# A change to a kernel

A Trainium2 kernel in Tile for eight cores. Each change is traced through the code before it is run; then its result is given, and at the end why.

## The inputs

From the reference program:

~~~python
kernel_name = 'mk_decoder_preln_d1_seqx_r4_251c52'
~~~

The reference program's inputs, by name, type and shape, before any split over the cores:

~~~text
x: bfloat16 [4, 1024, 256]
ctx_1024: bfloat16 [4, 77, 256]
L0_attn_qkv_w: bfloat16 [768, 256]
L0_attn_qkv_b: bfloat16 [768]
L0_attn_proj_w: bfloat16 [256, 256]
L0_attn_proj_b: bfloat16 [256]
L0_xattn_Wk: bfloat16 [256, 256]
L0_xattn_Wv: bfloat16 [256, 256]
L0_xattn_bv: bfloat16 [256]
L0_xattn_Wq: bfloat16 [256, 256]
L0_xattn_bq: bfloat16 [256]
L0_xattn_Wo: bfloat16 [256, 256]
L0_xattn_bo: bfloat16 [256]
L0_ffn_norm_weight: bfloat16 [256]
L0_ffn_router_w: bfloat16 [8, 256]
L0_ffn_router_b: bfloat16 [8]
L0_ffn_fc1_w: bfloat16 [8, 1024, 256]
L0_ffn_fc1_b: bfloat16 [8, 1024]
L0_ffn_fc2_w: bfloat16 [8, 256, 1024]
L0_ffn_fc2_b: bfloat16 [8, 256]
~~~

## The kernel

This version passes the check below. Parts that the changes do not touch are left out, as marked.

~~~python
import numpy as np
import ml_dtypes
import concourse.bass as bass
import concourse.tile as tile
from contextlib import ExitStack
from concourse import mybir
F32 = mybir.dt.float32
BF = mybir.dt.bfloat16
FH = mybir.dt.float16
AF = mybir.ActivationFunctionType
OP = mybir.AluOpType
AX = mybir.AxisListType
GROUPS = [list(range(8))]
CAP = 96
SHIFT = 64.0
NIT = 5
T1 = [-32.0, -24.0, -16.0, -12.0, -9.0, -7.0, -6.0, -5.0, -4.25, -3.5, -3.0, -2.5, -2.0, -1.5, -1.0, -0.5]
XW = 266
def input_shard_spec():
    b = ("core_a", "core_b")
    e = ("core_a", "core_b", "hbm")
    return {
        "x": (b, None, None),
        "ctx_1024": (b, None, None),
        "L0_ffn_fc1_w": (e, None, None),
        "L0_ffn_fc2_w": (e, None, None),
    }
def _tables():
# ... lines 29 to 36 left out
    oth = np.concatenate([p * 4 + t for t in range(4)])
    res = []
    for half in range(2):
        a, b = half * 512 + own, (1 - half) * 512 + oth
        res.append(np.concatenate([np.tile(m[i].T, (8, 1)) for i in (a, b) for m in (cos, sin)], 1))
    return np.ascontiguousarray(np.stack(res).astype(np.float16))
def _u16(a, dt):
    return np.ascontiguousarray(np.asarray(a).astype(dt)).view(np.uint16)
def _body(tc, ins, out, shared, safe, flag):
# ... lines 46 to 49 left out
    NCE, NCL = ce_d.shape[1], cl_d.shape[1]
    with ExitStack() as es:
        cpool = es.enter_context(tc.sbuf_pool(name="consts", bufs=1))
# ... lines 53 to 58 left out
        def bank3(name, shape, dt):
            return pp.tile(shape, dt, name=name, tag="S")
        def bank1(name, shape, dt, tag):
            return pq.tile(shape, dt, name=name, tag=tag)
        cet = cpool.tile([128, NCE], BF, name="cet")
        nc.scalar.dma_start(out=cet[:], in_=ce_d[:, :])
        x_sb = cpool.tile([128, 8, 256], BF, name="x_sb")
        xo = x_d[0, bass.ds(half * 512, 512), :].rearrange("(a S t) d -> S a (t d)", a=16, S=8)
        nc.sync.dma_start(out=x_sb[:, 0:4, :].rearrange("p t d -> p (t d)"), in_=xo)
        wq_sb = cpool.tile([128, 6, 256], BF, name="wq_sb", tag="tH")
        nc.sync.dma_start(out=wq_sb[:], in_=ins["L0_attn_qkv_w"][:, :].rearrange("(i p) d -> p i d", p=128))
        tab = cpool.tile([128, 4, 512], FH, name="tab")
# ... lines 71 to 74 left out
        qkb = cpool.tile([4, 128], BF, name="qkb")
        nc.sync.dma_start(out=qkb[:], in_=qb[0:512].rearrange("(i p) -> i p", p=128))
        nc.sync.dma_start(out=tab[:, 2:4, :], in_=tab_d[bass.ds(half, 1), :, 1024:2048].rearrange("h p c -> p (h c)"))
        I_bf, P_bf, I_h = cet[:, 0:128], cet[:, 128:256], cet[:, 256:384].bitcast(FH)
        mem_ = cet[:, 384:388].bitcast(F32)
        ME, MO = mem_[:, 0:1], mem_[:, 1:2]
        vrow = cpool.tile([4, 4, 32], BF, name="vrow")
        nc.gpsimd.memset(vrow[:], 0.0)
        for hh in range(2):
            nc.sync.dma_start(out=vrow[2 * hh:2 * hh + 2, :, 0:16],
                              in_=qb[512 + 128 * hh:640 + 128 * hh].rearrange("(j q d) -> q j d", j=4, q=2))
        wp_sb = cpool.tile([128, 2, 256], BF, name="wp_sb")
        nc.sync.dma_start(out=wp_sb[:], in_=ins["L0_attn_proj_w"][:, :].rearrange("(i p) d -> p i d", p=128))
        pb_b = cpool.tile([128, 256], BF, name="pb_b")
        nc.sync.dma_start(out=pb_b[:], in_=ins["L0_attn_proj_b"][:].unsqueeze(0).to_broadcast([128, 256]))
        w1_sb = cpool.tile([128, 8, 256], BF, name="w1_sb", tag="tC")
        nc.sync.dma_start(out=w1_sb[:], in_=ins["L0_ffn_fc1_w"][0, :, :].rearrange("(i p) d -> p i d", p=128))
        w2_sb = cpool.tile([128, 2, 1024], BF, name="w2_sb", tag="tD")
        nc.sync.dma_start(out=w2_sb[:], in_=ins["L0_ffn_fc2_w"][0, :, :].rearrange("(i p) d -> p i d", p=128))
        clt = cpool.tile([128, NCL], BF, name="clt")
# ... lines 95 to 97 left out
        IOTA = clt[:, 384:384 + CAP].bitcast(FH)
        o = 384 + CAP
        MTH, MTHN = clt[:, o:o + 16].bitcast(FH), clt[:, o + 16:o + 32].bitcast(FH)
        clf = clt[:, o + 32:].bitcast(F32)
        THR0, OFF1, CK = clf[:, 0:1], clf[:, 1:2], clf[:, 2:1 + NIT]
        STROW = clf[:, 1 + NIT:1 + NIT + 16 * (NIT + 1)]
        I_f = clf[:, 1 + NIT + 16 * (NIT + 1):1 + NIT + 16 * (NIT + 1) + 128]
        ctx_sb = cpool.tile([77, 256], BF, name="ctx_sb")
        nc.sync.dma_start(out=ctx_sb[:], in_=ins["ctx_1024"][0, :, :])
        xw = {}
        for n in ("Wk", "Wv", "Wq", "Wo"):
            xw[n] = cpool.tile([128, 2, 257], BF, name="x" + n)
            nc.sync.dma_start(out=xw[n][:, :, 0:256], in_=ins["L0_xattn_" + n][:, :].rearrange("(i p) d -> p i d", p=128))
        xrow = cpool.tile([2, 2, 128], BF, name="xrow")
        nc.sync.dma_start(out=xrow[0:1], in_=ins["L0_xattn_bq"][:].unsqueeze(0).rearrange("a (i p) -> a i p", p=128))
        nc.sync.dma_start(out=xrow[1:2], in_=ins["L0_xattn_bv"][:].unsqueeze(0).rearrange("a (i p) -> a i p", p=128))
        bo_row = cpool.tile([1, 256], BF, name="bo_row")
        nc.sync.dma_start(out=bo_row[:], in_=ins["L0_xattn_bo"][:].unsqueeze(0))
        nw_row = cpool.tile([2, 128], BF, name="nw_row")
        nc.sync.dma_start(out=nw_row[:], in_=ins["L0_ffn_norm_weight"][:].rearrange("(i p) -> i p", p=128))
        rw_sb = cpool.tile([8, 256], BF, name="rw_sb")
        nc.sync.dma_start(out=rw_sb[:], in_=ins["L0_ffn_router_w"][:, :])
        nw8 = cpool.tile([8, 256], BF, name="nw8")
        nc.sync.dma_start(out=nw8[:], in_=ins["L0_ffn_norm_weight"][:].unsqueeze(0).to_broadcast([8, 256]))
        rb_b = cpool.tile([128, 8], BF, name="rb_b")
        nc.sync.dma_start(out=rb_b[:], in_=ins["L0_ffn_router_b"][:].unsqueeze(0).to_broadcast([128, 8]))
        b1_sb = cpool.tile([64, 128], BF, name="b1_sb")
        nc.sync.dma_start(out=b1_sb[:], in_=ins["L0_ffn_fc1_b"][:, :].rearrange("e (f p) -> (e f) p", p=128))
        b2_sb = cpool.tile([8, 256], BF, name="b2_sb")
        nc.sync.dma_start(out=b2_sb[:], in_=ins["L0_ffn_fc2_b"][:, :])
        vaug = cpool.tile([128, 8, 16, 32], BF, name="vaug", tag="tG")
        nc.gpsimd.memset(vaug[:, :, :, 17:32], 0.0)
        nc.gpsimd.memset(vaug[:, :, :, 16:17], 1.0)
        wpad = cpool.tile([128, 2, 4, 4, 32], BF, name="wpad")
        nc.gpsimd.memset(wpad[:], 0.0)
        anorm = []
        for i in range(2):
            a = cpool.tile([128, 8, 32], BF, name=f"an{i}")
            nc.gpsimd.memset(a[:], 0.0)
            anorm.append(a)
        zrow = cpool.tile([1, 512], BF, name="zrow")
        nc.gpsimd.memset(zrow[:], 0.0)
        epsb = cpool.tile([128, 2], F32, name="epsb")
# ... lines 141 to 145 left out
        warm = cpool.tile([128, 512], BF, name="warm")
        nc.vector.memset(warm[:], 0.0)
        wps = bank1("warmps", [128, 512], F32, "O")
        for _ in range(9):
            nc.tensor.matmul(wps[:], lhsT=warm[:, 0:128], rhs=warm[:], start=True, stop=True)
        WT = cpool.tile([128, 2, 768], BF, name="WT")
        WR = cpool.tile([128, 2, 512], BF, name="WR")
        pw = bank3("pwA", [128, 4, 2, 128], BF)
        for i, ci in enumerate((0, 2)):
            for dh in range(2):
                nc.tensor.transpose(pw[:, i, dh, :], wq_sb[:, ci, dh * 128:(dh + 1) * 128], I_bf)
                nc.tensor.transpose(pw[:, 2 + i, dh, :], wq_sb[:, ci, dh * 128:(dh + 1) * 128], P_bf)
        for i, ci in enumerate((0, 2)):
            nc.scalar.copy(WT[:, :, ci * 128:(ci + 1) * 128], pw[:, i, :, :])
            nc.scalar.copy(WR[:, :, ci * 128:(ci + 1) * 128], pw[:, 2 + i, :, :])
        pv_ = bank1("pwV", [128, 2, 256], BF, "M")
        for dh in range(2):
            for i in range(2):
                nc.tensor.transpose(pv_[:, dh, i * 128:(i + 1) * 128], wq_sb[:, 4 + i, dh * 128:(dh + 1) * 128], I_bf)
        nc.scalar.copy(WT[:, :, 512:768], pv_[:])
        def side_wt1():
            p = bank1("pwB", [128, 4, 2, 128], BF, "M")
            for i, ci in enumerate((1, 3)):
                for dh in range(2):
                    nc.tensor.transpose(p[:, i, dh, :], wq_sb[:, ci, dh * 128:(dh + 1) * 128], I_bf)
                    nc.tensor.transpose(p[:, 2 + i, dh, :], wq_sb[:, ci, dh * 128:(dh + 1) * 128], P_bf)
            for i, ci in enumerate((1, 3)):
                nc.vector.tensor_copy(WT[:, :, ci * 128:(ci + 1) * 128], p[:, i, :, :])
                nc.vector.tensor_copy(WR[:, :, ci * 128:(ci + 1) * 128], p[:, 2 + i, :, :])
        pb_ = bank1("pbias", [128, 8], F32, "O")
        nc.tensor.matmul(pb_[:, 0:4], lhsT=qkb[:], rhs=I_bf[0:4, 0:4], start=True, stop=True)
        bcol = cpool.tile([128, 8], F32, name="bcol")
        bcb = cpool.tile([128, 4], BF, name="bcb")
# ... lines 179 to 182 left out
        xh = cpool.tile([128, 8, 256], FH, name="xh", tag="tA")
        xT = [cpool.tile([128, 2, 512], FH, name=f"xT{hb}", tag=f"tB{hb}") for hb in range(2)]
        def ln_stats(src, dst):
            st = wpool.tile([128, 6], F32, name="bnst")
            nc.vector.bn_stats(out=st[:], in_=src)
            nc.vector.bn_aggr(out=dst, in_=st[:])
        def ln1_norm(hb):
            mv = cpool.tile([128, 4, 2], F32, name=f"mv{hb}")
            rs = cpool.tile([128, 4], F32, name=f"rs{hb}")
            for i in range(4):
                ln_stats(x_sb[:, 4 * hb + i, :], mv[:, i, :])
            nc.scalar.activation(rs[:], mv[:, :, 1], AF.Ln, bias=EPS1)
            nc.scalar.activation(rs[:], rs[:], AF.Exp, scale=-0.5)
            for i in range(4):
                nc.vector.tensor_scalar(out=xh[:, 4 * hb + i, :], in0=x_sb[:, 4 * hb + i, :], scalar1=mv[:, i, 0:1],
                                        scalar2=rs[:, i:i + 1], op0=OP.subtract, op1=OP.mult)
        def ln1_t(hb):
            if hb == 0:
                pt = bank3("pxt", [128, 2, 512], FH)
            else:
                pt = bank1("pxt1", [128, 2, 512], FH, "O")
            for i in range(4):
                for dh in range(2):
                    nc.tensor.transpose(pt[:, dh, i * 128:(i + 1) * 128], xh[:, 4 * hb + i, dh * 128:(dh + 1) * 128], I_h)
            nc.scalar.copy(xT[hb][:, 0, :], pt[:, 0, :])
            (nc.vector if hb == 0 else nc.scalar).tensor_copy(xT[hb][:, 1, :], pt[:, 1, :]) if hb == 0 else nc.scalar.copy(xT[hb][:, 1, :], pt[:, 1, :])
        Qm = {}
        KT = {}
        rst = {}
        def rope_a(which, hh, ti, tag="M"):
            col, bi = (0, hh) if which == "q" else (256, 2 + hh)
            c0 = col + 128 * hh
            a = bank1("pa", [128, 512], F32, tag)
            for dh in range(2):
                nc.tensor.matmul(a[:], lhsT=WT[:, dh, c0:c0 + 128], rhs=xT[ti][:, dh, :], start=(dh == 0), stop=(dh == 1))
            t1 = wpool.tile([128, 512], FH, name="t1")
            nc.vector.scalar_tensor_tensor(out=t1[:], in0=a[:], scalar=bcol[:, bi:bi + 1], in1=tab[:, 2 * ti, :], op0=OP.add, op1=OP.mult)
            rst[which, hh, ti] = t1
        def rope_b(which, hh, ti, early=False, tag="M"):
            col, bi = (0, hh) if which == "q" else (256, 2 + hh)
            c0 = col + 128 * hh
            t1 = rst[which, hh, ti]
            r = bank1("pr2", [128, 512], F32, tag)
            for dh in range(2):
                nc.tensor.matmul(r[:], lhsT=WR[:, dh, c0:c0 + 128], rhs=xT[ti][:, dh, :], start=(dh == 0), stop=(dh == 1))
            t2 = wpool.tile([128, 512], FH, name="t2")
            if early:
                rb = wpool.tile([128, 512], FH, name="rb")
                nc.scalar.activation(rb[:], r[:], AF.Identity, bias=bcol[:, 4 + bi:5 + bi])
                nc.vector.tensor_tensor(out=t2[:], in0=rb[:], in1=tab[:, 2 * ti + 1, :], op=OP.mult)
            else:
                nc.vector.scalar_tensor_tensor(out=t2[:], in0=r[:], scalar=bcol[:, 4 + bi:5 + bi], in1=tab[:, 2 * ti + 1, :], op0=OP.add, op1=OP.mult)
            if which == "q":
                qr = wpool.tile([128, 512], FH, name="qr")
                nc.vector.tensor_tensor(out=qr[:], in0=t1[:], in1=t2[:], op=OP.add)
                for par in range(2):
                    q = cpool.tile([128, 512], FH, name=f"q{hh}{par}", tag=f"tQ{hh}{par}")
                    (nc.vector if par == 0 else nc.gpsimd).tensor_scalar(out=q[:], in0=qr[:], scalar1=(ME if par == 0 else MO), scalar2=None, op0=OP.mult)
                    Qm[(hh, par)] = q
            else:
                k = cpool.tile([128, 512], FH, name=f"k{hh}{ti}", tag=f"tK{hh}{ti}")
                nc.vector.tensor_tensor(out=k[:], in0=t1[:], in1=t2[:], op=OP.add)
                KT[(hh, ti)] = k
        def proj_v(kt2, eng, tag="M"):
            pv = bank1("pv", [128, 2, 256], F32, tag)
            for k in range(2):
                kt = kt2 * 2 + k
                for dh in range(2):
                    nc.tensor.matmul(pv[:, k, :], lhsT=xT[kt // 4][:, dh, (kt % 4) * 128:(kt % 4 + 1) * 128], rhs=WT[:, dh, 512:768],
                                     start=(dh == 0), stop=(dh == 1))
            dst, src = vaug[:, kt2 * 2:kt2 * 2 + 2, :, 0:16], pv[:].rearrange("p k (h d) -> p k h d", d=16)
            if eng is nc.scalar:
                nc.scalar.copy(dst, src)
            else:
                nc.vector.tensor_copy(dst, src)
        ln1_norm(0)
        ln1_t(0)
        rope_a("q", 0, 0, "M")
        rope_b("q", 0, 0, True, "O")
        rope_a("k", 0, 0, "M")
        rope_b("k", 0, 0, True, "O")
        ln1_norm(1)
        AT = [[cpool.tile([128, 256], BF, name=f"AT{qc}{qd}") for qd in range(4)] for qc in range(2)]
        rall = [cpool.tile([128, 4, 8], F32, name=f"rall{qc}") for qc in range(2)]
        units = [(qc, hh, par, kp, j) for qc in range(2) for hh in range(2) for par in range(2) for kp in range(4) for j in range(4)]
        groups = [units[i:i + 3] for i in range(0, len(units), 3)]
        stiles = {}
        ohalf = [None]
        def emit_s(g):
            s = bank3("s", [128, 3, 2, 256], F32)
            for k in range(2):
                for u, (qc, hh, par, kp, j) in enumerate(groups[g]):
                    kt = 2 * kp + k
                    nc.tensor.matmul(s[:, u, k, :], lhsT=KT[(hh, kt // 4)][32 * j:32 * j + 32, (kt % 4) * 128:(kt % 4 + 1) * 128],
                                     rhs=Qm[(hh, par)][32 * j:32 * j + 32, qc * 256:(qc + 1) * 256], start=True, stop=not safe)
                    if safe:
                        h = 8 * hh + 2 * j + par
                        nc.tensor.matmul(s[:, u, k, :], lhsT=I_bf[0:16, h:h + 1].to_broadcast([16, 128]), rhs=negm[:, qc * 256:(qc + 1) * 256],
                                         start=False, stop=True)
            stiles[g] = s
        def row_maxima():
            mx = cpool.tile([128, 4, 16], F32, name="rowmax")
            for hh in range(2):
                for par in range(2):
                    for j in range(4):
                        for qt in range(4):
                            p = bank3("prm", [128, 2, 512], F32)
                            for ti in range(2):
                                nc.tensor.matmul(p[:, ti, :], lhsT=Qm[(hh, par)][32 * j:32 * j + 32, qt * 128:(qt + 1) * 128],
                                                 rhs=KT[(hh, ti)][32 * j:32 * j + 32, :], start=True, stop=True)
                            h = 8 * hh + 2 * j + par
                            nc.vector.tensor_reduce(out=mx[:, qt, h:h + 1], in_=p[:].rearrange("p a b -> p (a b)"), axis=AX.X, op=OP.max)
            nmx = cpool.tile([128, 4, 16], BF, name="nrowmax")
            nc.vector.tensor_scalar(out=nmx[:], in0=mx[:], scalar1=-1.0, scalar2=None, op0=OP.mult)
            p = bank1("pnm", [16, 512], BF, "M")
            for qt in range(4):
                nc.tensor.transpose(p[:, qt * 128:(qt + 1) * 128], nmx[:, qt, :], I_bf)
            res = cpool.tile([16, 512], BF, name="negm")
            nc.vector.tensor_copy(res[:], p[:])
            return res
        def emit_pv(g, e):
            done = []
            for k in range(2):
                for u, (qc, hh, par, kp, j) in enumerate(groups[g]):
                    kt = 2 * kp + k
                    qd = 2 * hh + par
                    if ohalf[0] is None:
                        ohalf[0] = bank1("o", [128, 2, 256], F32, "O")
                    h = 8 * hh + 2 * j + par
                    nc.tensor.matmul(ohalf[0][32 * j:32 * j + 32, qd % 2, :], lhsT=vaug[:, kt, h, :], rhs=e[:, u, k, :],
                                     start=(kt == 0), stop=(kt == 7))
                    if kt == 7 and j == 3:
                        done.append((qc, qd))
            for qc, qd in done:
                finish_quad(qc, qd)
        def finish_quad(qc, qd):
            ot = wpool.tile([128, 8, 32], F32, name="ot")
            nc.vector.transpose(ot[:].rearrange("p a b -> p (a b)"), ohalf[0][:, qd % 2, :])
            rr = rall[qc][:, qd, :]
            nc.vector.reciprocal(rr, ot[:, :, 16])
            an = anorm[qd % 2]
            nc.vector.tensor_tensor(out=an[:, :, 0:16], in0=ot[:, :, 0:16], in1=rr.unsqueeze(2).to_broadcast([128, 8, 16]), op=OP.mult)
            nc.vector.transpose(AT[qc][qd][:], an[:].rearrange("p a b -> p (a b)"))
        WPT = cpool.tile([128, 4, 256], BF, name="WPT")
        G = cpool.tile([128, 2, 77], FH, name="G")
        Growb = cpool.tile([128, 77], F32, name="Growb")
        VO = cpool.tile([77, 256], FH, name="VO")
        def side_wp0():
            for f in range(2):
                for qd in range(4):
                    hh, par = qd // 2, qd % 2
                    src = wp_sb[:, f, 128 * hh:128 * hh + 128].rearrange("p (j q d) -> p j q d", q=2, d=16)[:, :, par, :]
                    nc.gpsimd.tensor_copy(wpad[:, f, qd, :, 0:16], src)
        def side_wp1(f):
            p = bank1("pwp", [128, 4, 128], BF, "M")
            for qd in range(4):
                nc.tensor.transpose(p[:, qd, :], wpad[:, f, qd, :, :].rearrange("p a b -> p (a b)"), I_bf)
            nc.vector.tensor_copy(WPT[:, :, f * 128:(f + 1) * 128], p[:])
        xst = {}
        def side_x012():
            p = bank1("px0", [128, 1024], BF, "M")
            for i in range(2):
                nc.tensor.transpose(p[:, 2 * i:2 * i + 2], xrow[:, i, :], I_bf[0:2, 0:2])
                nc.tensor.transpose(p[:, 8 + 78 * i:85 + 78 * i], ctx_sb[:, i * 128:(i + 1) * 128], I_bf[0:77, 0:77])
                for f in range(2):
                    o_ = 256 + i * 256 + f * 128
                    nc.tensor.transpose(p[:, o_:o_ + 128], xw["Wo"][:, f, i * 128:(i + 1) * 128], I_bf)
            cols = cpool.tile([128, 4], BF, name="xcols")
            nc.vector.tensor_copy(cols[:], p[:, 0:4])
            ctxT = cpool.tile([128, 2, 77], BF, name="ctxT")
            nc.vector.tensor_copy(ctxT[:], p[:, 8:164].rearrange("p (a b) -> p a b", a=2)[:, :, 0:77])
            woT = cpool.tile([128, 2, 256], BF, name="woT")
            nc.vector.tensor_copy(woT[:], p[:, 256:768].rearrange("p (a b) -> p a b", a=2))
            for i in range(2):
                nc.vector.tensor_copy(xw["Wq"][:, i, 256:257], cols[:, 2 * i:2 * i + 1])
            xst["cols"], xst["ctxT"], xst["woT"] = cols, ctxT, woT
            xst["B"] = cpool.tile([128, 2, 257], FH, name="Bm")
            xst["CT"] = cpool.tile([128, 2, 256], FH, name="CT")
        def side_x3(m):
            p = bank1("px3", [128, 257], F32, "M")
            for e in range(2):
                nc.tensor.matmul(p[:], lhsT=xw["Wk"][:, e, m * 128:(m + 1) * 128], rhs=xw["Wq"][:, e, :], start=(e == 0), stop=(e == 1))
            bm = cpool.tile([128, 1], F32, name=f"bm{m}")
            nc.vector.tensor_reduce(out=bm[:], in_=p[:, 0:256], axis=AX.X, op=OP.add)
            nc.vector.tensor_scalar(out=bm[:], in0=bm[:], scalar1=1.0 / 256.0, scalar2=None, op0=OP.mult)
            nc.vector.tensor_scalar(out=xst["B"][:, m, 0:256], in0=p[:, 0:256], scalar1=bm[:], scalar2=None, op0=OP.subtract)
            nc.vector.tensor_copy(xst["B"][:, m, 256:257], p[:, 256:257])
        def side_x4():
            B, ctxT = xst["B"], xst["ctxT"]
            p = bank1("px4", [128, 512], F32, "M")
            for m in range(2):
                for k in range(2):
                    nc.tensor.matmul(p[:, m * 77:m * 77 + 77], lhsT=B[:, k, m * 128:(m + 1) * 128], rhs=ctxT[:, k, :], start=(k == 0), stop=(k == 1))
            for k in range(2):
                nc.tensor.matmul(p[:, 154:231], lhsT=B[:, k, 256:257].to_broadcast([128, 128]), rhs=ctxT[:, k, :], start=(k == 0), stop=(k == 1))
            for e in range(2):
                nc.tensor.matmul(p[0:1, 256:512], lhsT=xst["cols"][:, 2 * e + 1:2 * e + 2], rhs=xst["woT"][:, e, :], start=(e == 0), stop=False)
# ... lines 380 to 382 left out
            brow = cpool.tile([1, 256], FH, name="brow")
            nc.vector.tensor_copy(brow[:], p[0:1, 256:512])
            xst["brow"] = brow
        def side_x5():
            p = bank1("px5", [128, 2, 256], F32, "M")
            for m in range(2):
                for e in range(2):
                    nc.tensor.matmul(p[:, m, :], lhsT=xw["Wv"][:, e, m * 128:(m + 1) * 128], rhs=xst["woT"][:, e, :], start=(e == 0), stop=(e == 1))
            nc.vector.tensor_copy(xst["CT"][:], p[:])
        def side_x7():
            p = bank1("px7", [77, 256], F32, "M")
            for k in range(2):
                nc.tensor.matmul(p[:], lhsT=xst["ctxT"][:, k, :], rhs=xst["CT"][:, k, :], start=(k == 0), stop=False)
            nc.tensor.matmul(p[:], lhsT=ONE_h[0:1, 0:77], rhs=xst["brow"][:], start=False, stop=True)
            nc.vector.tensor_copy(VO[:], p[:])
        mine1 = cpool.tile([128, 2, 1024], BF, name="mine1", tag="tE")
        mine2 = cpool.tile([128, 8, 256], BF, name="mine2", tag="tF")
        w1all = cpool.tile([128, 8, 2048], BF, name="w1all")
        w2all = cpool.tile([128, 8, 2048], BF, name="w2all")
        def side_w1(q4):
            p = bank1("pw1", [128, 4, 128], BF, "M")
            dh, fq = q4 // 2, q4 % 2
            for f in range(4):
                nc.tensor.transpose(p[:, f, :], w1_sb[:, fq * 4 + f, dh * 128:(dh + 1) * 128], I_bf)
            nc.vector.tensor_copy(mine1[:, dh, fq * 512:(fq + 1) * 512], p[:])
        def side_w2(q4):
            p = bank1("pw2", [128, 2, 256], BF, "M")
            for k in range(2):
                f = q4 * 2 + k
                for h in range(2):
                    nc.tensor.transpose(p[:, k, h * 128:(h + 1) * 128], w2_sb[:, h, f * 128:(f + 1) * 128], I_bf)
            nc.vector.tensor_copy(mine2[:, q4 * 2:q4 * 2 + 2, :], p[:])
        def exchange(dst, src, **pat):
            with tc.collective(replica_groups=GROUPS, shared_outs=[dst], sems=1) as cc:
                (recv,) = cc.sems
                inc = cc.remote_dma_broadcast_einops(dst, src, remote_sem=recv, **pat)
                cc.wait_inc(recv, inc, acquire=[dst])
        nwc = cpool.tile([128, 2], F32, name="nwc")
        rwT = cpool.tile([128, 2, 8], FH, name="rwT")
        b1T = cpool.tile([128, 64], F32, name="b1T")
        def side_cols0():
            rw32 = cpool.tile([8, 256], F32, name="rw32")
            rwm = cpool.tile([8, 1], F32, name="rwm")
            nc.vector.tensor_tensor(out=rw32[:], in0=rw_sb[:], in1=nw8[:], op=OP.mult)
            nc.vector.tensor_reduce(out=rwm[:], in_=rw32[:], axis=AX.X, op=OP.add)
            nc.vector.tensor_scalar(out=rwm[:], in0=rwm[:], scalar1=1.0 / 256.0, scalar2=None, op0=OP.mult)
            rwc = cpool.tile([8, 256], FH, name="rwc")
            nc.vector.tensor_scalar(out=rwc[:], in0=rw32[:], scalar1=rwm[:], scalar2=None, op0=OP.subtract)
            xst["rwc"] = rwc
        def side_cols():
            p = bank1("pc", [128, 96], BF, "M")
            pf = p[:].bitcast(FH)
            nc.tensor.transpose(p[:, 0:2], nw_row[:], I_bf[0:2, 0:2])
            for i in range(2):
                nc.tensor.transpose(pf[:, 8 + 8 * i:16 + 8 * i], xst["rwc"][:, i * 128:(i + 1) * 128], I_h[0:8, 0:8])
            nc.tensor.transpose(p[:, 32:96], b1_sb[:], I_bf[0:64, 0:64])
            nc.vector.tensor_copy(nwc[:], p[:, 0:2])
            nc.vector.tensor_copy(rwT[:], pf[:, 8:24].rearrange("p (a b) -> p a b", b=8))
            nc.vector.tensor_copy(b1T[:], p[:, 32:96])
        xb = cpool.tile([128, 4, 256], F32, name="xb", tag="tI")
        def side_vb0():
            p = bank1("pvb", [128, 4], BF, "M")
            nc.tensor.transpose(p[:], vrow[:].rearrange("p a b -> p (a b)"), I_bf[0:4, 0:4])
            vcol = cpool.tile([128, 4], BF, name="vcol")
            nc.vector.tensor_copy(vcol[:], p[:])
            xst["vcol"] = vcol
        def side_vb1():
            p = bank1("pvb2", [128, 256], F32, "M")
            for qd in range(4):
                nc.tensor.matmul(p[:], lhsT=xst["vcol"][:, qd:qd + 1].to_broadcast([128, 128]), rhs=WPT[:, qd, :], start=(qd == 0), stop=(qd == 3))
            pbe = cpool.tile([128, 256], F32, name="pbe")
            nc.vector.tensor_tensor(out=pbe[:], in0=p[:], in1=pb_b[:], op=OP.add)
            for i in range(4):
                nc.gpsimd.tensor_tensor(out=xb[:, i, :], in0=x_sb[:, i, :], in1=pbe[:], op=OP.add)
        x2r = [cpool.tile([128, 2, XW], F32, name=f"x2r{qc}") for qc in range(2)]
        xh3 = [cpool.tile([128, 2, 256], FH, name=f"xh3{qc}") for qc in range(2)]
        vals = cpool.tile([128, 2, 256], F32, name="vals", tag="tB1")
        st = {}
        def t_tiles(qc):
            st["x1", qc] = cpool.tile([128, 2, 256], F32, name=f"x1{qc}", tag=("tC", "tD")[qc])
            st["x1h", qc] = cpool.tile([128, 2, 256], FH, name=f"x1h{qc}", tag=f"u{qc}")
            st["mv2", qc] = cpool.tile([128, 2, 2], F32, name=f"mv2{qc}")
        def t_pmm(qc, k, p):
            for qd in range(4):
                nc.tensor.matmul(p, lhsT=AT[qc][qd][:, k * 128:(k + 1) * 128], rhs=WPT[:, qd, :], start=(qd == 0), stop=(qd == 3))
        def t_x1h(qc, k, p):
            nc.vector.tensor_tensor(out=st["x1h", qc][:, k, :], in0=p, in1=xb[:, 2 * qc + k, :], op=OP.add)
        def t_x1(qc, k, p):
            x1 = st["x1", qc]
            nc.vector.tensor_tensor(out=x1[:, k, :], in0=p, in1=xb[:, 2 * qc + k, :], op=OP.add)
            ln_stats(x1[:, k, :], st["mv2", qc][:, k, :])
        def t_proj0(k):
            if k == 0:
                t_tiles(0)
            p = bank1("pproj", [128, 256], F32, "M")
            t_pmm(0, k, p[:])
            t_x1h(0, k, p[:])
            t_x1(0, k, p[:])
        def t_ln2(qc):
            rs2 = cpool.tile([128, 2], F32, name=f"rs2{qc}")
            nc.scalar.activation(rs2[:], st["mv2", qc][:, :, 1], AF.Ln, bias=EPS1)
            nc.scalar.activation(rs2[:], rs2[:], AF.Exp, scale=-0.5)
            st["rs2", qc] = rs2
        def t_xt2(qc):
            xT2 = cpool.tile([128, 2, 256], FH, name=f"xT2{qc}", tag=f"v{qc}")
            pt = bank1("pxt2", [128, 2, 256], FH, "M")
            for k in range(2):
                for dh in range(2):
                    nc.tensor.transpose(pt[:, dh, k * 128:(k + 1) * 128], st["x1h", qc][:, k, dh * 128:(dh + 1) * 128], I_h)
            if qc == 0:
                nc.vector.tensor_copy(xT2[:], pt[:])
            else:
                nc.scalar.copy(xT2[:], pt[:])
            st["xT2", qc] = xT2
        def t_sc(qc):
            ps = bank1("psx", [128, 2, 128], F32, "M" if qc == 0 else "O")
            xT2 = st["xT2", qc]
            for k in range(2):
                for dh in range(2):
                    nc.tensor.matmul(ps[:, k, 0:77], lhsT=xT2[:, dh, k * 128:(k + 1) * 128], rhs=G[:, dh, :], start=(dh == 0), stop=(dh == 1))
            sb = cpool.tile([128, 2, 77], F32, name=f"sb{qc}")
            for k in range(2):
                nc.vector.scalar_tensor_tensor(out=sb[:, k, :], in0=ps[:, k, 0:77], scalar=st["rs2", qc][:, k:k + 1], in1=Growb[:], op0=OP.mult, op1=OP.add)
            mx = cpool.tile([128, 2], F32, name=f"mx{qc}")
            nc.vector.tensor_reduce(out=mx[:], in_=sb[:], axis=AX.X, op=OP.max)
            nc.vector.tensor_scalar(out=mx[:], in0=mx[:], scalar1=-1.0 / 16.0, scalar2=None, op0=OP.mult)
            es_t = cpool.tile([128, 2, 77], FH, name=f"es{qc}")
            ssum = cpool.tile([128, 2], F32, name=f"ssum{qc}")
            for k in range(2):
                nc.scalar.activation(es_t[:, k, :], sb[:, k, :], AF.Exp, bias=mx[:, k:k + 1], scale=1.0 / 16.0, accum_out=ssum[:, k:k + 1])
            rsum = cpool.tile([128, 2], F32, name=f"rsum{qc}")
            nc.vector.reciprocal(rsum[:], ssum[:])
            st["es", qc], st["rsum", qc] = es_t, rsum
        def t_et(qc):
            pe = bank1("pet", [77, 256], FH, "M")
            for k in range(2):
                nc.tensor.transpose(pe[:, k * 128:(k + 1) * 128], st["es", qc][:, k, :], I_h)
            esT = cpool.tile([77, 256], FH, name=f"esT{qc}")
            nc.vector.tensor_copy(esT[:], pe[:])
            st["esT", qc] = esT
        def t_x2(qc):
            x2 = cpool.tile([128, 2, XW], F32, name=f"x2{qc}", tag=("tA", "tA1")[qc])
            x2h = cpool.tile([128, 2, 256], FH, name=f"x2h{qc}", tag=f"u{qc}")
            p = bank1("px8", [128, 2, 256], F32, "M" if qc == 0 else "O")
            for k in range(2):
                nc.tensor.matmul(p[:, k, :], lhsT=st["esT", qc][:, k * 128:(k + 1) * 128], rhs=VO[:], start=True, stop=True)
            for dst in (x2h, x2):
                for k in range(2):
                    nc.vector.scalar_tensor_tensor(out=dst[:, k, 0:256], in0=p[:, k, :], scalar=st["rsum", qc][:, k:k + 1],
                                                   in1=st["x1", qc][:, k, :], op0=OP.mult, op1=OP.add)
            st["x2", qc], st["x2h", qc] = x2, x2h
        def t_ln3(qc):
            x2 = st["x2", qc]
            mv3 = cpool.tile([128, 2, 2], F32, name=f"mv3{qc}")
            rs3 = cpool.tile([128, 2], F32, name=f"rs3{qc}")
            for k in range(2):
                ln_stats(x2[:, k, 0:256], mv3[:, k, :])
            nc.scalar.activation(rs3[:], mv3[:, :, 1], AF.Ln, bias=EPS2, scale=1.0 + 1e-5)
            nc.scalar.activation(rs3[:], rs3[:], AF.Exp, scale=-0.5)
            nc.gpsimd.tensor_copy(x2[:, :, 264:265], mv3[:, :, 0:1])
            nc.gpsimd.tensor_copy(x2[:, :, 265:266], rs3[:].unsqueeze(2))
            st["rs3", qc] = rs3
        def t_xt3(qc):
            pt = bank1("pxt3", [128, 2, 256], FH, "M")
            for k in range(2):
                for dh in range(2):
                    nc.tensor.transpose(pt[:, dh, k * 128:(k + 1) * 128], st["x2h", qc][:, k, dh * 128:(dh + 1) * 128], I_h)
            xT3 = cpool.tile([128, 2, 256], FH, name=f"xT3{qc}", tag=f"v{qc}")
            if qc == 0:
                nc.vector.tensor_copy(xT3[:], pt[:])
            else:
                nc.scalar.copy(xT3[:], pt[:])
            st["xT3", qc] = xT3
        def t_lg(qc):
            xT3 = st["xT3", qc]
            pl = bank1("pl", [128, 2, 8], F32, "M" if qc == 0 else "O")
            for k in range(2):
                for dh in range(2):
                    nc.tensor.matmul(pl[:, k, :], lhsT=xT3[:, dh, k * 128:(k + 1) * 128], rhs=rwT[:, dh, :], start=(dh == 0), stop=(dh == 1))
            lg = cpool.tile([128, 2, 8], F32, name=f"lg{qc}")
            for k in range(2):
                nc.vector.scalar_tensor_tensor(out=lg[:, k, :], in0=pl[:, k, :], scalar=st["rs3", qc][:, k:k + 1], in1=rb_b[:], op0=OP.mult, op1=OP.add)
            lm = cpool.tile([128, 2], F32, name=f"lm{qc}")
            nc.vector.tensor_reduce(out=lm[:], in_=lg[:], axis=AX.X, op=OP.max)
            nc.vector.tensor_tensor(out=lg[:], in0=lg[:], in1=lm[:].unsqueeze(2).to_broadcast([128, 2, 8]), op=OP.subtract)
            ex = cpool.tile([128, 2, 8], F32, name=f"ex{qc}")
            nc.scalar.activation(ex[:], lg[:], AF.Exp)
            ls = cpool.tile([128, 2], F32, name=f"ls{qc}")
            nc.vector.tensor_reduce(out=ls[:], in_=ex[:], axis=AX.X, op=OP.add)
            nc.scalar.activation(ls[:], ls[:], AF.Ln)
            lrep = cpool.tile([128, 2, 16, 8], F32, name=f"lrep{qc}", tag=("lrep", "tK00")[qc])
            nc.vector.tensor_tensor(out=lrep[:], in0=lg[:].unsqueeze(2).to_broadcast([128, 2, 16, 8]),
                                    in1=ls[:].unsqueeze(2).unsqueeze(3).to_broadcast([128, 2, 16, 8]), op=OP.subtract)
            st["lrep", qc] = lrep
        def t_send(qc):
            lrep = st["lrep", qc]
            p = bank1("plr", [128, 2, 128], F32, "M")
            for k in range(2):
                nc.tensor.transpose(p[:, k, :], lrep[:, k, :, :].rearrange("p a b -> p (a b)"), I_f)
            lt = cpool.tile([128, 256], F32, name=f"lt{qc}", tag=("lt", "tK01")[qc])
            nc.vector.tensor_copy(lt[:], p[:].rearrange("p a b -> p (a b)"))
            exchange(vals[:, qc, :], lt[:], rearrange="R (g S) c -> S (g R) c")
            nc.gpsimd.tensor_copy(st["x2", qc][:, :, 256:264], lrep[:, :, 0, :])
            exchange(x2r[qc][:], st["x2", qc][:], rearrange="R (S a) t d -> S (R a) t d")
        def t_norm(qc):
            for k in range(2):
                (nc.vector if qc == 0 else nc.gpsimd).tensor_scalar(
                    out=xh3[qc][:, k, :], in0=x2r[qc][:, k, 0:256], scalar1=x2r[qc][:, k, 264:265], scalar2=x2r[qc][:, k, 265:266],
                    op0=OP.subtract, op1=OP.mult)
# ... lines 592 to 605 left out
        }
        if not safe:
            emit_s(0)
            emit_s(1)
        proj_v(0, nc.scalar, "M")
        ln1_t(1)
        proj_v(1, nc.scalar, "M")
        rope_a("k", 0, 1, "M")
        rope_b("k", 0, 1, True, "O")
        if safe:
            for g in range(9):
                for f in side.pop(g, []):
                    f()
            negm = row_maxima()
            emit_s(0)
            emit_s(1)
        for g in range(len(groups)):
            n = len(groups[g])
            e = epool.tile([128, 3, 2, 256], BF, name="e")
            nc.scalar.activation(e[:, 0:n, :, :], stiles[g][:, 0:n, :, :], AF.Exp, bias=0.0 if safe else -SHIFT, scale=0.25)
            if g < 2:
                emit_pv(g, e)
            if g + 2 < len(groups):
                emit_s(g + 2)
            if g >= 2:
                emit_pv(g, e)
            for f in side.pop(g, []):
                f()
        assert not side
        order.close()
        pj = bank3("pproj1", [128, 2, 512], F32)
        t_tiles(1)
        for k in range(2):
            t_pmm(1, k, pj[:, k, 0:256])
        for k in range(2):
            t_x1h(1, k, pj[:, k, 0:256])
        t_xt2(1)
        for k in range(2):
            t_x1(1, k, pj[:, k, 0:256])
        for f in (t_ln2, t_sc, t_et, t_x2, t_xt3, t_ln3, t_lg, t_send):
            f(1)
        t_norm(0)
        okt = cpool.tile([128, 3, 32], F32, name="okt")
        ok = cpool.tile([128, 1], F32, name="ok")
        okall = cpool.tile([128, 8], F32, name="okall")
        def check_softmax():
            for qc in range(2):
                r = rall[qc][:].rearrange("p a b -> p (a b)")
                nc.gpsimd.tensor_scalar(out=okt[:, 0, :], in0=r, scalar1=1e-35, scalar2=None, op0=OP.is_ge)
                nc.gpsimd.tensor_scalar(out=okt[:, 2, :], in0=r, scalar1=1e30, scalar2=None, op0=OP.is_le)
                nc.gpsimd.tensor_tensor(out=okt[:, 0, :], in0=okt[:, 0, :], in1=okt[:, 2, :], op=OP.mult)
                if qc == 1:
                    nc.gpsimd.tensor_tensor(out=okt[:, 0, :], in0=okt[:, 0, :], in1=okt[:, 1, :], op=OP.mult)
                nc.gpsimd.tensor_scalar(out=okt[:, 2, 0:2], in0=st["mv2", qc][:, :, 1], scalar1=1e30, scalar2=None, op0=OP.is_le)
                nc.gpsimd.tensor_tensor(out=okt[:, 1, :], in0=okt[:, 0, :], in1=okt[:, 2, 0:1].to_broadcast([128, 32]), op=OP.mult)
                nc.gpsimd.tensor_tensor(out=okt[:, 1, :], in0=okt[:, 1, :], in1=okt[:, 2, 1:2].to_broadcast([128, 32]), op=OP.mult)
        def check_slots():
            nc.gpsimd.tensor_scalar(out=okt[:, 2, :], in0=pos1[:].rearrange("p a b -> p (a b)"), scalar1=CAP + 0.5, scalar2=None, op0=OP.is_le)
            nc.gpsimd.tensor_tensor(out=okt[:, 2, :], in0=okt[:, 2, :], in1=okt[:, 1, :], op=OP.mult)
            nc.vector.tensor_reduce(out=ok[:], in_=okt[:, 2, :], axis=AX.X, op=OP.min)
            exchange(okall[:], ok[:], repeat="R p f -> S p (R f)")
        def raise_flag():
            om = cpool.tile([128, 1], BF, name="okmin")
            nc.vector.tensor_reduce(out=om[:], in_=okall[:], axis=AX.X, op=OP.min)
            p = pm("pflag", [1, 1], F32, "A")
            nc.tensor.matmul(p[:], lhsT=om[:], rhs=ONE_bf[:, 0:1], start=True, stop=True)
            nc.vector.tensor_scalar(out=flag[:], in0=p[:], scalar1=127.5, scalar2=None, op0=OP.is_lt)
        if not safe:
            check_softmax()
        ps1.close()
        ps2 = es.enter_context(ExitStack())
        ph_pool = ps2.enter_context(tc.psum_pool(name="ph", bufs=2))
        pm_pool = ps2.enter_context(tc.psum_pool(name="pm", bufs=1))
        def pm(name, shape, dt, tag):
            return pm_pool.tile(shape, dt, name=name, tag=tag)
        def small(name):
            return wpool.tile([128, 1], F32, name=name)
        tall = cpool.tile([128, 8], F32, name="tall")
        junk = cpool.tile([128, 256], BF, name="junk", tag="tK10")
        junka = cpool.tile([128, 256], BF, name="junka", tag="tK11")
        junk16 = cpool.tile([128, 16], BF, name="junk16")
        wck = cpool.tile([128, NIT - 1], F32, name="wck")
        tmine = cpool.tile([128, 1], F32, name="tmine")
        counting = es.enter_context(ExitStack())
        counting.enter_context(nc.allow_low_precision(reason="counts of at most 256 are exact in fp16"))
        thr = THR0
        for k in range(NIT):
            cnt = wpool.tile([128, 2], FH, name="cnt")
            nc.vector.tensor_scalar(out=junk[:], in0=vals[:, 0, :], scalar1=thr, scalar2=None, op0=OP.is_ge, op1=OP.add, accum_out=cnt[:, 0:1])
            nc.scalar.activation(junka[:], vals[:, 1, :], AF.Sign, bias=thr, scale=-1.0, accum_out=cnt[:, 1:2])
            pc = pm("pcnt", [128, 16], F32, "A")
            nc.tensor.matmul(pc[:], lhsT=cnt[:, 0:1].to_broadcast([128, 128]), rhs=MTH, start=True, stop=False)
            nc.tensor.matmul(pc[:], lhsT=cnt[:, 1:2].to_broadcast([128, 128]), rhs=MTHN, start=False, stop=True)
            lim = 511.5 - 8 * 128
            if k == 0:
                d, w = small("d"), cpool.tile([128, 1], F32, name="w")
                lo = small("lo")
                nc.vector.scalar_tensor_tensor(out=junk16[:], in0=pc[:], scalar=lim, in1=STROW[:, 16:32], op0=OP.is_ge, op1=OP.mult, accum_out=d[:])
                nc.vector.tensor_scalar(out=w[:], in0=d[:], scalar1=float(T1[1] - T1[0]), scalar2=None, op0=OP.add)
                d = small("d")
                nc.vector.scalar_tensor_tensor(out=junk16[:], in0=pc[:], scalar=lim, in1=STROW[:, 0:16], op0=OP.is_ge, op1=OP.mult, accum_out=d[:])
                nc.vector.tensor_scalar(out=lo[:], in0=d[:], scalar1=float(T1[0]), scalar2=None, op0=OP.add)
                th = small("th")
                nc.vector.scalar_tensor_tensor(out=th[:], in0=OFF1, scalar=w[:], in1=lo[:], op0=OP.mult, op1=OP.add)
                nc.vector.tensor_scalar(out=wck[:], in0=CK, scalar1=w[:], scalar2=None, op0=OP.mult)
                thr = th[:]
            else:
                d = small("d")
                nc.vector.scalar_tensor_tensor(out=junk16[:], in0=pc[:], scalar=lim, in1=STROW[:, 16 + 16 * k:32 + 16 * k], op0=OP.is_ge, op1=OP.mult, accum_out=d[:])
                if k < NIT - 1:
                    tmp, lom = small("tmp"), small("lom")
                    nc.vector.tensor_tensor(out=tmp[:], in0=lo[:], in1=wck[:, k - 1:k], op=OP.add)
                    nc.vector.scalar_tensor_tensor(out=lom[:], in0=w[:], scalar=-16.0 ** -k, in1=lo[:], op0=OP.mult, op1=OP.add)
                    th = small("th")
                    nc.vector.scalar_tensor_tensor(out=th[:], in0=d[:], scalar=w[:], in1=tmp[:], op0=OP.mult, op1=OP.add)
                    lo = small("lo")
                    nc.vector.scalar_tensor_tensor(out=lo[:], in0=d[:], scalar=w[:], in1=lom[:], op0=OP.mult, op1=OP.add)
                    thr = th[:]
                else:
                    tmp = small("tmp")
                    nc.vector.tensor_tensor(out=tmp[:], in0=lo[:], in1=wck[:, k - 1:k], op=OP.add)
                    nc.vector.scalar_tensor_tensor(out=tmine[:], in0=d[:], scalar=w[:], in1=tmp[:], op0=OP.mult, op1=OP.add)
            if k == 1:
                t_norm(1)
        counting.close()
        exchange(tall[:], tmine[:], repeat="R p f -> S p (R f)")
        M = cpool.tile([128, 4, 8], BF, name="M")
        prob = cpool.tile([128, 4, 8], F32, name="prob")
        for qc in range(2):
            nc.scalar.activation(prob[:, 2 * qc:2 * qc + 2, :], x2r[qc][:, :, 256:264], AF.Exp)
        gdum = cpool.tile([128, 1], F32, name="gdum")
        nc.scalar.activation(gdum[:], prob[:, 3, 0:1], AF.Gelu)
        for qc in range(2):
            nc.vector.tensor_tensor(out=M[:, 2 * qc:2 * qc + 2, :], in0=x2r[qc][:, :, 256:264], in1=tall[:].unsqueeze(1).to_broadcast([128, 2, 8]), op=OP.is_ge)
        ppos = pm("ppos", [128, 4, 8], F32, "A")
        for t in range(4):
# ... lines 742 to 744 left out
        pos1 = cpool.tile([128, 4, 8], F32, name="pos1")
# ... lines 746 to 748 left out
        sel = cpool.tile([128, 4, 8, CAP], FH, name="sel", tag="tI")
        selw = cpool.tile([128, 4, 8, CAP], FH, name="selw", tag="tH")
        selT = cpool.tile([CAP, 4, 8, 128], FH, name="selT", tag="tG")
        def one_hot(eng, t, e):
            eng.tensor_scalar(out=sel[:, t, e, :], in0=IOTA, scalar1=pos1[:, t, e:e + 1], scalar2=None, op0=OP.is_equal)
        def sel_pair(q):
            for t in range(4):
                for e in (2 * q, 2 * q + 1):
                    one_hot(nc.vector, t, e)
        if not safe:
            sel_pair(0)
        gm = cpool.tile([128, 4, 8], F32, name="gm")
        nc.gpsimd.tensor_tensor(out=gm[:], in0=prob[:], in1=M[:], op=OP.mult)
        gs = cpool.tile([128, 4], F32, name="gs")
# ... lines 763 to 765 left out
        wgt = cpool.tile([128, 4, 8], F32, name="wgt")
        nc.vector.tensor_tensor(out=wgt[:], in0=gm[:], in1=gs[:].unsqueeze(2).to_broadcast([128, 4, 8]), op=OP.mult)
        xeT = [cpool.tile([128, 2, 2 * CAP], FH, name=f"xeT{q}", tag=f"tQ{q // 2}{q % 2}") for q in range(4)]
        def gather(q):
            pg = pm("pg", [128, 2, 256], F32, "D")
            for dh in range(2):
                for t in range(4):
                    nc.tensor.matmul(pg[:, dh, 0:2 * CAP], lhsT=xh3[t // 2][:, t % 2, dh * 128:(dh + 1) * 128],
                                     rhs=sel[:, t, 2 * q:2 * q + 2, :].rearrange("p a b -> p (a b)"), start=(t == 0), stop=(t == 3))
            for dh in range(2):
                nc.scalar.activation(xeT[q][:, dh, :], pg[:, dh, 0:2 * CAP], AF.Copy, scale=nwc[:, dh:dh + 1])
# ... lines 777 to 782 left out
        wgtT = cpool.tile([8, 4, 128], BF, name="wgtT")
        nc.vector.tensor_copy(wgtT[:], pwt[:])
        Y = cpool.tile([CAP, 8, 256], FH, name="Y", tag="tA")
        accs = [None, None]
        def ffn_h(e):
            ph = ph_pool.tile([128, 2, 512], F32, name="ph")
            for f in range(8):
                for dh in range(2):
                    nc.tensor.matmul(ph[:, f // 4, (f % 4) * CAP:(f % 4 + 1) * CAP], lhsT=w1all[:, e, dh * 1024 + f * 128:dh * 1024 + (f + 1) * 128],
                                     rhs=xeT[e // 2][:, dh, (e % 2) * CAP:(e % 2 + 1) * CAP], start=(dh == 0), stop=(dh == 1))
            hb = wpool.tile([128, 8, CAP], BF, name="hb")
            nc.vector.tensor_tensor(out=hb[:].rearrange("p (a b) c -> p a b c", a=2), in0=ph[:, :, 0:4 * CAP].rearrange("p a (b c) -> p a b c", c=CAP),
                                    in1=b1T[:, e * 8:e * 8 + 8].rearrange("p (a b) -> p a b", a=2).unsqueeze(3).to_broadcast([128, 2, 4, CAP]), op=OP.add)
            H = wpool.tile([128, 8, CAP], BF, name="H")
            nc.scalar.activation(H[:], hb[:], AF.Gelu)
            return H
        def ffn_y(e, H):
            py = pm("py", [CAP, 256], F32, "D")
            for f in range(8):
                nc.tensor.matmul(py[:], lhsT=H[:, f, :], rhs=w2all[:, e, f * 256:(f + 1) * 256], start=(f == 0), stop=(f == 7))
            nc.scalar.copy(Y[:, e, :], py[:])
        def sel_t(e):
            for t in range(4):
                nc.vector.tensor_scalar(out=selw[:, t, e, :], in0=IOTA, scalar1=pos1[:, t, e:e + 1], scalar2=wgt[:, t, e:e + 1], op0=OP.is_equal, op1=OP.mult)
            pst = pm("pst", [CAP, 4, 128], FH, "A")
            for t in range(4):
                nc.tensor.transpose(pst[:, t, :], selw[:, t, e, :], I_h)
            nc.scalar.copy(selT[:, :, e, :], pst[:])
        def combine(e):
            if e == 0:
                accs[0] = pm("acc0", [128, 2, 256], F32, "B")
                accs[1] = pm("acc1", [128, 2, 256], F32, "C")
                for a in accs:
                    nc.tensor.matmul(a[:].rearrange("p a b -> p (a b)"), lhsT=ONE_bf[0:1, :], rhs=zrow[:], start=True, stop=False)
                for t in range(4):
                    nc.tensor.matmul(accs[t // 2][:, t % 2, :], lhsT=wgtT[:, t, :], rhs=b2_sb[:], start=False, stop=False)
            for t in range(4):
                nc.tensor.matmul(accs[t // 2][:, t % 2, :], lhsT=selT[:, t, e, :], rhs=Y[:, e, :], start=False, stop=(e == 7 and t % 2 == 1))
        def slot_experts():
            prev = None
            for e in range(8):
                H = ffn_h(e)
# ... lines 825 to 839 left out
        res = cpool.tile([128, 4, 256], F32, name="res", tag="tI") if safe else None
        def dense_experts():
            xnT = cpool.tile([128, 2, 512], FH, name="xnT", tag="tH")
# ... lines 843 to 848 left out
            for t in range(4):
                p = pm("pb2", [128, 256], F32, "D")
                nc.tensor.matmul(p[:], lhsT=wgtT[:, t, :], rhs=b2_sb[:], start=True, stop=True)
                nc.vector.tensor_copy(res[:, t, :], p[:])
            for e in range(8):
                H = cpool.tile([128, 8, 512], BF, name="Hd", tag="tG")
                for f in range(8):
                    ph = ph_pool.tile([128, 512], F32, name="phd", tag="ph")
# ... lines 857 to 860 left out
                for t in range(4):
                    p = pm("pyd", [128, 256], F32, "D")
                    for f in range(8):
                        nc.tensor.matmul(p[:], lhsT=H[:, f, t * 128:(t + 1) * 128], rhs=w2all[:, e, f * 256:(f + 1) * 256], start=(f == 0), stop=(f == 7))
                    nc.vector.scalar_tensor_tensor(out=res[:, t, :], in0=p[:], scalar=wgt[:, t, e:e + 1], in1=res[:, t, :], op0=OP.mult, op1=OP.add)
        if safe:
            dense_experts()
        else:
            slot_experts()
        fin = cpool.tile([128, 4, 256], BF, name="fin", tag="tC")
        allf = [cpool.tile([128, 8, 256], BF, name=f"allf{t}", tag=("tI", "tH", "tE", "tF")[t]) for t in range(4)]
        ov = out.rearrange("b s d -> (b s) d").rearrange("(p S t) d -> p S t d", S=8, t=4)
        for t in range(4):
            nc.vector.tensor_tensor(out=fin[:, t, :], in0=res[:, t, :] if safe else accs[t // 2][:, t % 2, :], in1=x2r[t // 2][:, t % 2, 0:256], op=OP.add)
        with tc.collective(replica_groups=GROUPS, shared_outs=[a[:] for a in allf], sems=4) as cc:
            for t in range(4):
# ... lines 877 to 880 left out
def kernel(tc: tile.TileContext, ins: dict, outs: list) -> None:
# ... lines 882 to 897 left out
    strow = np.concatenate([np.tile(np.concatenate([d_lo, d_w])[None, :], (128, 1))] +
                           [np.full((128, 16), 16.0 ** -k) for k in range(1, NIT)], 1)
    mth = (idx[:, None] // 8 == np.arange(16)[None, :]).astype(np.float32)
    cl = np.concatenate([
        _u16(np.ones((128, 128)), bf), _u16(idx[:, None] < idx[None, :], bf), _u16(np.ones((128, 128)), np.float16),
        _u16(np.tile(np.arange(1, CAP + 1)[None, :], (128, 1)), np.float16),
# ... lines 904 to 908 left out
    shared = {"half": pid % 2, "ce": ce_d, "cl": cl_d, "tab": tab_d}
    with tc.sbuf_pool(name="flag", bufs=1) as fpool:
        flag = fpool.tile([1, 1], mybir.dt.int32, name="flag")
        _body(tc, ins, outs[0], shared, False, flag)
        redo = nc.values_load(flag[0:1, 0:1], min_val=0, max_val=1)
        with tc.If(redo > 0):
            _body(tc, ins, outs[0], shared, True, None)
~~~

## The check

Each version is built for the chip and then run in the instruction-level simulator with its race detector on. The run must end, and the outputs must be finite and agree with the reference within bounds. A version can fail by a data race, a semaphore race, a deadlock, NaN or inf, wrong values, a read of memory that it has not written, or a refusal by the build. The simulator fills memory that was never written with NaN and refuses most reads of bytes that still belong to an earlier tile. Tile gives a tile its slot at its first write; tiles of one tag take their slots in the order in which the code first writes them, while other ready work may be reordered; a deadlock over slots is found when the kernel is built.

## Change 1, to the kernel above

~~~diff
--- before.py
+++ after.py
@@ -669,7 +669,7 @@
             nc.vector.tensor_reduce(out=om[:], in_=okall[:], axis=AX.X, op=OP.min)
             p = pm("pflag", [1, 1], F32, "A")
             nc.tensor.matmul(p[:], lhsT=om[:], rhs=ONE_bf[:, 0:1], start=True, stop=True)
-            nc.vector.tensor_scalar(out=flag[:], in0=p[:], scalar1=127.5, scalar2=None, op0=OP.is_lt)
+            nc.vector.tensor_scalar(out=flag[:], in0=p[:], scalar1=128.5, scalar2=None, op0=OP.is_lt)
         if not safe:
             check_softmax()
         ps1.close()
~~~

### Trace

1. The diff has one hunk, in `raise_flag`: the immediate of the `is_lt` compare goes from 127.5 to 128.5. It touches the PSUM tile `pflag` (pool `pm`, tag "A", [1, 1], read) and `flag` (SBUF int32 [1, 1], written). No shape, tag, index or semaphore changes.

2. Which values can `p` take? `ok` is a `tensor_reduce` min over products of compare results, so each entry is 0 or 1. `exchange(okall[:], ok[:], repeat="R p f -> S p (R f)")` gives [128, 8], and `om` is its min per partition. The matmul of `om` with `ONE_bf[:, 0:1]` sums 128 such values. All good gives 128, one bad partition 127, none good 0. Against 127.5 the results are 0, 1, 1. Against 128.5 they are 1, 1, 1. So `flag` is 1 on every finite run.

3. Is the write legal? The immediate is an fp32 constant, the input is PSUM read by VectorE, and the output is SBUF. `values_load(..., min_val=0, max_val=1)` receives 1, within range. This closes.

4. What follows at run time? `with tc.If(redo > 0)` is now taken on every core. All eight write the constant result, so no core takes the branch alone and waits on absent peers in `exchange`. The body for `safe=True` was already built in the passing version, so slot deadlocks and space refusals there do not depend on the constant.

5. Does the second body depend on leftovers? `_body` opens a new ExitStack and loads its tiles anew: `x_sb`, weights, `vaug` memsets at 16:17 and 17:32, `anorm` and `zrow` memsets. Projections fill `vaug[..., 0:16]`. `mine1`, `mine2` and the exchanges are traced again, each with its own `sems` and `acquire`. The end of the body writes the output again, from `fin`, which adds `x2r` to `res`. The same outputs are written twice, and Tile orders tracked accesses. Some collective lines are left out.

6. Do the safe scores come out right? `row_maxima` loops hh, par, j, qt, 2*2*4*4 = 64 tiles, each [128, 2, 512], two banks, reduced into `mx[:, qt, h]`, h = 8*hh + 2*j + par, covering 0 to 15. `nmx` is its negative in bf16, transposed to `negm` [16, 512]. In `emit_s` the second matmul takes column h of the identity, K=16, and adds row h of `negm` to every key. Exp then runs with bias 0 and scale 0.25: the exponent is near 0 at the maximum, so no overflow and a nonzero denominator. The constant shift cancels in `reciprocal(rr, ot[:, :, 16])`.

7. Are the needed `Qm` and `KT` there? `side.pop(g, [])` for g 0 to 8 runs before `row_maxima`, while `ohalf[0]` is still None. The side table is left out, but the names were resolved at trace time already, since this body was built.

8. Could the accumulation pair in `emit_s` collide? The score matmul for j=3 uses rows 96 to 127; the `negm` matmul uses rows 0 to 15; both write `s[:, u, k, :]`, one bank. The Trainium skill states that different row tiles must not write one PSUM bank at the same time, and that software has to keep them apart. Here the pair is back to back on TensorE, with no printed separation. For j=0 the row group is shared and it closes. For j=1, 2, 3 the hazard is real on silicon; whether the simulator's detector models it is not shown. This stays open as a possible fault.

9. Does the dense path give the reference values? `res[:, t, :]` starts from the `wgtT` by `b2_sb` product, then for each of eight experts adds `wgt[:, t, e:e + 1]` times the output. The last trip, e=7, completes the sum; `fin` adds `x2r`. Same selection by `M`, same weights, no capacity slots, so nothing is dropped. `res` and `allf0` share tag "tI", with `res` read by `fin` before the collective writes. Lines inside `dense_experts` are left out.

10. Weighing: the change makes the fallback unconditional, which costs time but recomputes the same function. No fault is certain. Ranked first among the possible ones is the row-tile bank overlap in step 8, then a defect in unprinted fallback lines. The riskiest new access is the second write of the output, closed by Tile ordering tracked accesses (step 5). The forecast is a pass, with moderate confidence.

Verdict before the run: it passes the check (chance of passing: 70 in 100).

### Result

The version failed with a data race.

~~~text
concourse.bass_interp.WorkerRaceCondition: Worker process crashed during simulation: 1 (exit code 1), 2 (exit code 1), 3 (exit code 1), 4 (exit code 1), 5 (exit code 1), 6 (exit code 1), 7 (exit code 1), 8 (exit code 1)
Worker 1 raised bass_rust.PsumBankConflict: PSUM bank conflict (core 0): PE WRITE(s_2792) and the earlier PE WRITE(s_2792) both use PSUM bank 1, partitions 0-31, and nothing orders them: the earlier instruction is PE instruction #2546 and engine PE is only synchronized with PE instructions through #2540. PSUM collision: two Tensor Engine matmuls from different row tiles (stationary operands at SBUF partitions 32 and 0, tiling mode 32x128) write the same PSUM bank quadrant (partitions 0-127 and 0-127) without ordering. The PE array runs different row tiles of one tiling mode concurrently; on tr [cut]
Prior Instruction I-2795 :  PE Matmult out=[dt.float32@s_2792_set+512:[[1536, 128], [1, 256]]] in=[dt.float16@q00_2351_set+16384:[[512, 32], [1, 256]], dt.float16@k00_2367_set+16384:[[512, 32], [1, 128]]] start_tensor_calc=True stop_tensor_calc=False tile_size=(32, 128) tile_position=(32, 0) ldweights=False  layer=timed_kernel
Current Instruction I-2796 :  PE Matmult out=[dt.float32@s_2792_set+512:[[1536, 128], [1, 256]]] in=[dt.bfloat16@negm_2790_set:[[512, 16], [1, 256]], dt.bfloat16@cet_2193_set+2:[[388, 16], [0, 128]]] start_tensor_calc=False stop_tensor_calc=True tile_size=(32, 128) tile_position=(0, 0) ldweights=False  layer=timed_kernel
Prior Instruction Traceback:
File "kernel.py", line 915, in kernel
_body(tc, ins, outs[0], shared, True, None)
File "kernel.py", line 620, in _body
emit_s(0)
File "kernel.py", line 276, in emit_s
nc.tensor.matmul(s[:, u, k, :], lhsT=KT[(hh, kt // 4)][32 * j:32 * j + 32, (kt % 4) * 128:(kt % 4 + 1) * 128],
E
~~~

## Trying a fix

Step 8 found this: for u=1, j=1 the score matmul I-2795 at tile_position (32, 0) and the `negm` matmul I-2796 at (0, 0) write PSUM bank 1 at s_2792+512 unordered. The message is cut. A copy of `negm` in each row group lets both share a row tile.

~~~diff
--- before.py
+++ after.py
@@ -278,5 +278,6 @@
                     if safe:
                         h = 8 * hh + 2 * j + par
-                        nc.tensor.matmul(s[:, u, k, :], lhsT=I_bf[0:16, h:h + 1].to_broadcast([16, 128]), rhs=negm[:, qc * 256:(qc + 1) * 256],
+                        nc.tensor.matmul(s[:, u, k, :], lhsT=I_bf[32 * j:32 * j + 32, 32 * j + h:32 * j + h + 1].to_broadcast([32, 128]),
+                                         rhs=negm[32 * j:32 * j + 32, qc * 256:(qc + 1) * 256],
                                          start=False, stop=True)
             stiles[g] = s
@@ -293,10 +294,12 @@
                             h = 8 * hh + 2 * j + par
                             nc.vector.tensor_reduce(out=mx[:, qt, h:h + 1], in_=p[:].rearrange("p a b -> p (a b)"), axis=AX.X, op=OP.max)
-            nmx = cpool.tile([128, 4, 16], BF, name="nrowmax")
-            nc.vector.tensor_scalar(out=nmx[:], in0=mx[:], scalar1=-1.0, scalar2=None, op0=OP.mult)
-            p = bank1("pnm", [16, 512], BF, "M")
+            nmx = cpool.tile([128, 4, 4, 32], BF, name="nrowmax")
+            nc.gpsimd.memset(nmx[:], 0.0)
+            for j in range(4):
+                nc.vector.tensor_scalar(out=nmx[:, :, j, 0:16], in0=mx[:], scalar1=-1.0, scalar2=None, op0=OP.mult)
+            p = bank1("pnm", [128, 512], BF, "M")
             for qt in range(4):
-                nc.tensor.transpose(p[:, qt * 128:(qt + 1) * 128], nmx[:, qt, :], I_bf)
-            res = cpool.tile([16, 512], BF, name="negm")
+                nc.tensor.transpose(p[:, qt * 128:(qt + 1) * 128], nmx[:, qt, :, :].rearrange("p a b -> p (a b)"), I_bf)
+            res = cpool.tile([128, 512], BF, name="negm")
             nc.vector.tensor_copy(res[:], p[:])
             return res
~~~

Both matmuls of each pair now have K=32 at row 32*j, so they share a row tile and queue order suffices. Identity column 32*j+h picks row 32*j+h, and the padded rows hold zero. `nrowmax` grows from 128 to 1024 bytes per partition, `pnm` stays at 1 KiB in one bank. The main risk is a second fault further on in the fallback, whose `dense_experts` is partly left out and which runs here for the first time. Chance of passing: 77 in 100.

The patched version passed the check.

The flag is still always 1, so the fallback executes on all eight cores, and the run ended without the bank conflict and with outputs within the bounds. It was not run on a chip. The patch cures the fault: both matmuls of each pair use row tile j, and no wait is added. Nothing of the change is given up; `nrowmax` costs 896 bytes more per partition. The edits in the two hunks depend on one another and were tested only together. The printed lines show no other place to mend.

## Why change 1 failed

The deciding rule is in the message and in the Trainium skill's PSUM page: different row tiles must not write one PSUM bank quadrant at the same time, and software must keep them apart. Within one tile, Tile gives two TensorE writes to one bank queue order only, which is not enough across row tiles of one tiling mode. Before the change the compare gave 0 when all entries were good, so `_body(..., True, None)` was built but not executed. A chip would be harmed too: the skill page records error 1004 at four or more fp32 columns per matmul, and here there are 256.

The trace in hindsight. Step 8 left its fault "open" because "whether the simulator's detector models it is not shown". Step 10 called no fault certain, although step 4 had shown that the branch is always taken and `units[1]` has j=1. The check lists a data race, and the skill page says that two such TensorE writes raise `PSUM_COLLISION`; that should have decided the forecast. Step 10 was also wrong to call the second write of the output the riskiest new access: it was the `negm` matmul of `emit_s(0)`.

No step said that the safe body had been built but not executed before; the earlier pass proved nothing about a run of it.

Step 9's claim about the dense path was not reached in the failing version; the patched version ran it, and its outputs were within the bounds.

To carry over. When a changed constant makes a never-executed branch run, check that branch as new code. Where two TensorE instructions write one PSUM bank quadrant, whether or not they accumulate, compare the start partitions of their stationary operands: writes from different row tiles of one tiling mode can collide unless something beyond queue order separates them.
